# A change to a kernel

A Trainium2 kernel in raw Bass. Each change is traced through the code before it is run; then its result is given, and at the end why.

## The inputs

From the reference program:

~~~python
kernel_name = 'mk_seq_preln_d1_jaxref_r8_b95a69'
~~~

The reference program's inputs, by name, type and shape:

~~~text
L0_attn_x: float32 [4, 512, 128]
L0_attn_ln_g: float32 [128]
L0_attn_ln_b: float32 [128]
L0_attn_W_in: float32 [128, 512]
L0_attn_conv_w: float32 [256, 4]
L0_attn_conv_b: float32 [256]
L0_attn_W_xp: float32 [256, 40]
L0_attn_W_dt: float32 [8, 256]
L0_attn_b_dt: float32 [256]
L0_attn_A_log: float32 [256, 16]
L0_attn_D_param: float32 [256]
L0_attn_W_out: float32 [256, 128]
L0_attn_res_scale: float32 [1]
L0_ffn_t_emb: float32 [4, 128]
L0_ffn_sw1: float32 [128, 256]
L0_ffn_sb1: float32 [256]
L0_ffn_sw3: float32 [128, 256]
L0_ffn_sb3: float32 [256]
L0_ffn_sw2: float32 [256, 128]
L0_ffn_sb2: float32 [128]
L0_ffn_w1: float32 [8, 128, 128]
L0_ffn_b1: float32 [8, 128]
L0_ffn_w2: float32 [8, 128, 128]
L0_ffn_b2: float32 [8, 128]
~~~

## The kernel

This version passes the check below. Parts that the changes do not touch are left out, as marked.

~~~python
import concourse.bass as bass
from concourse import mybir
from contextlib import ExitStack
SEQS, T, D = 4, 512, 128
E, N, R, TAPS = 256, 16, 8, 4
HALF = 2
CH = T // 128
EXPERTS, CLASS = 8, T // 8
HID = 256
VECS = 2 + 5 * HALF + EXPERTS
VECS1 = 2 + 2 * HALF
EPS = 1e-5
# ... lines 13 to 74 stand in the diff
def classes_of(e):
    return [next(j for j in range(8) if experts_of(j)[k] == e) for k in range(2)]
def build(nc, x, ln_g, ln_b, W_in, conv_w, conv_b, W_xp, W_dt, b_dt, A_log, D_param, W_out, res_scale,
          sw1, sb1, sw3, sb3, sw2, sb2, w1, b1, w2, b2, route, out):
    f32, bf16 = mybir.dt.float32, mybir.dt.bfloat16
    ALU, ACT = mybir.AluOpType, mybir.ActivationFunctionType
    USES = bank_uses()
    bc_scratch = nc.dram_tensor("bc_scratch", (SEQS, N, 2, T), f32, kind="Internal").ap()
    with ExitStack() as ctx:
        def sb(name, shape, dt=f32):
            return ctx.enter_context(nc.sbuf_tensor(name, shape, dt))
        def ps(name, shape):
            return ctx.enter_context(nc.psum_tensor(name, shape, f32))
        def sem(name):
            return ctx.enter_context(nc.semaphore(name))
        ident = sb("ident", [128, 128])
        vec_rows, vec_rows2 = sb("vec_rows", [VECS1, 128]), sb("vec_rows2", [VECS - VECS1, 128])
        cols = sb("cols", [128, VECS])
        g_col, b_col = cols[:, 0:1], cols[:, 1:2]
        cb_col, dtb_col, d_col, sb1_col, sb3_col = (cols[:, 2 + 2 * i:4 + 2 * i] for i in range(5))
        b1_col = cols[:, 12:VECS]
        w_in = sb("w_in", [128, 2 * E])
        w_conv = sb("w_conv", [128, TAPS, E])
        xp_in = sb("xp_in", [128, HALF, R + 2 * N])
        w_xp = sb("w_xp", [128, HALF, ROWS])
        w_dt = sb("w_dt", [ROWS, E])
        a_log, a_exp, a_neg = sb("a_log", [128, HALF, N]), sb("a_exp", [128, HALF, N]), sb("a_neg", [128, HALF, N])
        w_out = sb("w_out", [128, HALF, D])
        rs_col = sb("rs_col", [128, 1])
        w_s1, w_s3, w_s2 = sb("w_s1", [128, HID]), sb("w_s3", [128, HID]), sb("w_s2", [128, HALF, D])
# ... lines 105 to 115 stand in the diff
        bexp, brelu, bln, bcor = (sb(n, [128, HALF, T]) for n in ("bexp", "brelu", "bln", "bcor"))
        dt, wdt = sb("dt", [128, 2, HALF, T]), sb("wdt", [128, 2, HALF, T])
        bcbc = sb("bcbc", [128, RING * STATES, 2, T])
        decay_sb = sb("decay_sb", [128, DECAYS - 2, T])
        drive = sb("drive", [128, DRIVES, HALF, T])
        h = sb("h", [128, 2, HALF, T])
        hc = sb("hc", [128, HCS, HALF, T])
        xn = hc[:, 0:2].rearrange("p r h t -> p (r h t)").rearrange("p (b c d) -> p b c d", b=SEQS, c=CH)
        yd, yg = sb("yd", [128, HALF, T]), sb("yg", [128, HALF, T])
        taps = yd[:, :, :].rearrange("p h t -> p (h t)").rearrange("p (e k) -> p e k", k=TAPS)
        w_e2 = yg[:, :, :].rearrange("p h t -> p (h t)").rearrange("p (e c) -> p e c", e=EXPERTS)
        x1, x1b = sb("x1", [128, CH, D]), sb("x1b", [128, CH, D])
        xn2, xT = sb("xn2", [128, CH, D]), sb("xT", [128, T])
        hs1, hs = sb("hs1", [128, HALF, T]), yd
        he = sb("he", [128, EXPERTS, 2 * CLASS])
        fo = hs1[:, 0]
        res = sb("res", [128, 2, CH, D])
        decay_ps = [ps(f"decay{i}", [128, T]) for i in range(2)]
        decay = [decay_sb[:, i, :] for i in range(DECAYS - 2)] + [bk[:, :] for bk in decay_ps]
        yacc = ps("yacc", [128, HALF, T])
        bank = [ps(f"bank{i}", [128, T]) for i in range(BANKS)]
        early = [yacc[:, 0, :], yacc[:, 1, :], decay_ps[1][:, :]]
        x_in = [sem(f"x_in{b}") for b in range(SEQS)]
        in_vecs, in_vecs2, in_w_in, in_w_mid, in_w_scan, in_w_ffn = (
            sem(n) for n in ("in_vecs", "in_vecs2", "in_w_in", "in_w_mid", "in_w_scan", "in_w_ffn"))
# ... lines 141 to 148 stand in the diff
        bcbc_in = [sem(f"bcbc_in{i}") for i in range(RING)]
        babs_ok, brelu_ok, bexp_ok, bln_ok = (sem(n) for n in ("babs_ok", "brelu_ok", "bexp_ok", "bln_ok"))
        bcor_ok, bcor2_ok, bsum_ok, dt_ok, wdt_ok = (sem(n) for n in ("bcor_ok", "bcor2_ok", "bsum_ok", "dt_ok", "wdt_ok"))
        filled = sem("filled")
        freed = [sem(f"freed{i}") for i in range(BANKS)]
        decay_ok, drive_ok, scan_ok, hc_ok, yacc_ok = (
            sem(n) for n in ("decay_ok", "drive_ok", "scan_ok", "hc_ok", "yacc_ok"))
        yd_ok, yg_ok, x1_ok, x1b_ok, xn2_ok, xT_ok = (sem(n) for n in ("yd_ok", "yg_ok", "x1_ok", "x1b_ok", "xn2_ok", "xT_ok"))
        hs1_ok, hs_ok, he_ok, fo_ok, res_ok = (sem(n) for n in ("hs1_ok", "hs_ok", "he_ok", "fo_ok", "res_ok"))
        stored = sem("stored")
        def tokens(v):
# ... lines 160 to 166 stand in the diff
                                 op=ALU.add).then_inc(bsum_ok, halves)
            elif s == "dt":
                eng.wait_ge(bln_ok, done)
                eng.wait_ge(bsum_ok, done)
                on.tensor_tensor(out=dt[:, b % 2, hfs], in0=bln[:, hfs, :], in1=brelu[:, hfs, :],
                                 op=ALU.add).then_inc(dt_ok, halves)
            else:
                eng.wait_ge(dt_ok, done)
                if b == 0:
                    eng.wait_ge(u2_ok, 2)
                on.tensor_tensor(out=wdt[:, b % 2, hfs], in0=dt[:, b % 2, hfs], in1=u2[:, b % 2, hfs],
                                 op=ALU.mult).then_inc(wdt_ok, halves)
        def gate(eng, on, b):
            eng.wait_ge(yd_ok, 2 * (b + 1))
            if b == 0:
                eng.wait_ge(e2h_ok, 1)
            if b >= 1:
                eng.wait_ge(x1_ok, b)
            on.tensor_tensor(out=yg[:, :, :], in0=yd[:, :, :], in1=gz[:, b % 2], op=ALU.mult).then_inc(yg_ok, 1)
        def drives(g):
            return g + 2
        block = ctx.enter_context(nc.Block())
        @block.sync
        def _(sp):
            for b in range(SEQS):
                for jj in range(2):
                    sp.dma_start(xin[64 * jj:64 * jj + 64, b], tokens(x[b])[jj]).then_inc(x_in[b], 16)
                if b == 0:
                    sp.dma_start(w_in[:, :], W_in).then_inc(in_w_in, 16)
                    sp.dma_start(taps.rearrange("p e k -> p (e k)"),
# ... lines 197 to 219 left out
            for item in order("SP"):
# ... lines 221 to 232 left out
                if item[0] == "store":
                    b = item[1]
# ... lines 235 to 237 left out
            sp.wait_ge(stored, 32 * SEQS)
        @block.gpsimd
        def _(pool):
            chain, tt = [0], nc.gpsimd.tensor_tensor
            def link(ins):
                chain[0] += 1
                ins.then_inc(pool_chain, 1)
                pool.wait_ge(pool_chain, chain[0])
# ... lines 246 to 265 stand in the diff
                    pool.wait_ge(wdt_ok, 2 * (b + 1))
                if g % STATES == 0:
                    pool.wait_ge(bcbc_in[g // STATES % RING], 16 * (g // STATES // RING + 1))
                if g >= DRIVES:
                    pool.wait_ge(scan_ok, 2 * (g - DRIVES + 1))
                nc.gpsimd.tensor_tensor(out=drive[:, g % DRIVES], in0=wdt[:, b % 2],
                                        in1=bcbc[:, g % (RING * STATES), 0, :].unsqueeze(1).broadcast_to([128, HALF, T]),
                                        op=ALU.mult).then_inc(drive_ok, 1)
            for item in order("POOL"):
                s, b = item[0], item[1]
                if s == "unit":
                    g = N * b + item[2]
                    if g == 0:
                        pool.wait_ge(bcbc_in[0], 16)
                        for hf in range(HALF):
                            pool.wait_ge(wdt_ok, hf + 1)
                            nc.gpsimd.tensor_tensor(out=drive[:, 0, hf], in0=wdt[:, 0, hf], in1=bcbc[:, 0, 0, :],
                                                    op=ALU.mult).then_inc(drive_ok, 1)
                        for ahead in range(1, LEAD):
                            unit(ahead)
                    if g + LEAD < N * SEQS:
# ... lines 287 to 310 stand in the diff
                    if b >= 1:
                        pool.wait_ge(res_ok, b)
                    tt(out=x1b[:, :, :], in0=x1[:, :, :], in1=bias_tok[:, :, :], op=ALU.add).then_inc(x1b_ok, 1)
        @block.scalar
        def _(act):
            fn = nc.scalar.activation
# ... lines 317 to 320 left out
            def full(step, b):
                u = USES[step, b]
                act.wait_ge(filled, u + 1)
                return bank[u % BANKS], u % BANKS
            def log_exp():
                nc.scalar.preload_act_table_set("natural_log_exp_and_others")
            def decays(g):
                b, n = divmod(g, N)
                for hf in range(HALF):
# ... lines 330 to 336 left out
                    if r >= DECAYS:
                        act.wait_ge(scan_ok, r - DECAYS + 1)
                    fn(decay[r % DECAYS], dt[:, b % 2, hf, :], ACT.Exp,
                       scale=a_neg[:, hf, n:n + 1]).then_inc(decay_ok, 1)
            for item in order("ACT"):
                s, b = item[0], item[1]
                if s == "unit":
                    g = N * b + item[2]
                    if g == 0:
                        act.wait_ge(aneg_ok, 1)
                        for ahead in range(LEAD):
                            decays(ahead)
                    if g + LEAD < N * SEQS:
# ... lines 350 to 367 stand in the diff
                    act.wait_ge(xnT_ok, b + 1)
                    act.sem_inc(freed[k], 1)
                elif s in ("u0", "u1"):
                    m, k = full(s, b)
                    hf = int(s[1])
# ... lines 373 to 380 stand in the diff
                    m, k = full(s, b)
                    hf = int(s[1])
                    if b >= 2:
# ... lines 384 to 391 stand in the diff
                    act.wait_ge(small_ok, b + 1)
                    act.sem_inc(freed[k], 1)
                elif s in ("soft", "relu", "exp", "ln"):
                    for hfs in ([slice(0, 1), slice(1, 2)] if b == 0 else [slice(0, HALF)]):
                        halves, done = hfs.stop - hfs.start, 2 * b + hfs.stop
                        if s in ("soft", "relu"):
                            for hf in range(hfs.start, hfs.stop):
                                m, k = full(f"dt{hf}", b)
                                if b >= 1:
                                    act.wait_ge(bcor2_ok, 2 * b)
# ... lines 402 to 410 left out
                        if s in ("soft", "ln"):
                            act.wait_ge(bexp_ok, done)
                            fn(bln[:, hfs, :], bexp[:, hfs, :], ACT.Ln, bias=1.0).then_inc(bln_ok, halves)
                        if s == "soft":
                            act.wait_ge(brelu_ok, hfs.stop)
                            act.sem_inc(freed[k], 1)
                elif s == "tr2":
                    m, k = full(s, b)
                    fn(xT[:, :], m[:, :], ACT.Identity).then_inc(xT_ok, 1)
                    act.wait_ge(xT_ok, b + 1)
                    act.sem_inc(freed[k], 1)
                elif s in ("s0", "s1"):
# ... lines 423 to 430 stand in the diff
                    m, k = full(s, b)
                    for i in range(4):
# ... lines 433 to 440 stand in the diff
                    m, k = full(s, b)
                    fn(fo[:, :], m[:, :], ACT.Identity).then_inc(fo_ok, 1)
                    act.wait_ge(fo_ok, b + 1)
                    act.sem_inc(freed[k], 1)
        @block.tensor
        def _(pe):
            mm = nc.tensor.matmul
            def take(step, b):
                u = USES[step, b]
                if u >= BANKS:
                    pe.wait_ge(freed[u % BANKS], u // BANKS)
                return bank[u % BANKS]
            def accumulate(g):
# ... lines 454 to 457 left out
                for hf in range(HALF):
                    ins = mm(yacc[:, hf, :], ident[:, :], hc[:, g % HCS, hf], start=(n == 0), stop=(n == N - 1))
                ins.then_inc(yacc_ok, 1)
            for item in order("PE"):
                s, b = item[0], item[1]
                if s == "unit":
                    n = item[2]
                    g = N * b + n
                    if g == 0:
                        pe.wait_ge(xnT_ok, SEQS)
                    if n >= 1:
# ... lines 469 to 475 stand in the diff
                    pe.wait_ge(in_vecs, 16 * 4)
                    nc.tensor.transpose(take(s, b)[:, 0:VECS1], vec_rows[:, :], ident[0:VECS1, 0:VECS1]).then_inc(filled, 1)
                elif s == "cols2":
                    pe.wait_ge(in_vecs2, 16 * 4)
                    rows = VECS - VECS1
                    nc.tensor.transpose(take(s, b)[:, 0:rows], vec_rows2[:, :], ident[0:rows, 0:rows]).then_inc(filled, 1)
                elif s == "bias":
                    pe.wait_ge(in_w_ffn, 16 * 10)
                    m = take(s, b)
                    for c in range(CH):
# ... lines 486 to 513 stand in the diff
                        ins.then_inc(filled, 1)
                elif s in ("z0", "z1"):
                    m = take(s, b)
                    hf = int(s[1])
                    mm(m[:, :], w_in[:, E + hf * 128:E + (hf + 1) * 128], xnT[:, b, TAPS - 1:],
                       start=True, stop=True).then_inc(filled, 1)
                elif s == "xd":
                    m = take(s, b)
                    if b == 0:
                        pe.wait_ge(xpw_ok, 3 * HALF)
                    pe.wait_ge(u2_ok, 2 * (b + 1))
                    for hf in range(HALF):
                        ins = mm(m[0:ROWS, :], w_xp[:, hf, :], u2[:, b % 2, hf], start=(hf == 0), stop=(hf == 1))
# ... lines 527 to 535 left out
                elif s == "wo":
                    m = take(s, b)
                    pe.wait_ge(yg_ok, b + 1)
                    for c in range(CH):
                        for hf in range(HALF):
                            ins = mm(m[:, c * D:(c + 1) * D], yg[:, hf, c * 128:(c + 1) * 128], w_out[:, hf, :],
                                     start=(hf == 0), stop=(hf == 1))
                    ins.then_inc(filled, 1)
                elif s == "tr2":
                    m = take(s, b)
                    pe.wait_ge(xn2_ok, CH * (b + 1))
                    for c in range(CH):
                        ins = nc.tensor.transpose(m[:, c * 128:(c + 1) * 128], xn2[:, c, :], ident[:, :])
                    ins.then_inc(filled, 1)
                elif s in ("s0", "s1", "g0", "g1"):
                    m = take(s, b)
                    hf = int(s[1])
                    pe.wait_ge(xT_ok, b + 1)
                    w = w_s1 if s[0] == "s" else w_s3
                    mm(m[:, :], w[:, hf * 128:(hf + 1) * 128], xT[:, :], start=True, stop=True).then_inc(filled, 1)
                elif s in ("eu0", "eu1"):
                    m = take(s, b)
                    for i in range(4):
                        e = 4 * int(s[2]) + i
                        for k, j in enumerate(classes_of(e)):
                            ins = mm(m[:, i * 128 + k * CLASS:i * 128 + (k + 1) * CLASS], w_e1[:, e, :],
                                     xT[:, j * CLASS:(j + 1) * CLASS], start=True, stop=True)
                    ins.then_inc(filled, 1)
# ... lines 564 to 582 stand in the diff
                    for c in range(CH):
                        ins = nc.tensor.transpose(m[:, c * 128:(c + 1) * 128], fo[:, c * 128:(c + 1) * 128], ident[:, :])
                    ins.then_inc(filled, 1)
        @block.vector
        def _(dve):
            v = nc.vector
            def full(step, b):
                u = USES[step, b]
                dve.wait_ge(filled, u + 1)
                return bank[u % BANKS], u % BANKS
            def stats(src, stat, mv, stat_ok, mv_ok, b):
                for c in range(CH):
                    v.bn_stats(out=stat[:, b, c, :], in_=src[:, c, :]).then_inc(stat_ok, 1)
# ... lines 596 to 601 stand in the diff
                v.tensor_scalar(bcor[:, hfs, :], bexp[:, hfs, :], 1.0, 1.0, ALU.add, ALU.subtract).then_inc(bcor_ok, halves)
                dve.wait_ge(bcor_ok, done)
                v.tensor_tensor(out=bcor[:, hfs, :], in0=bexp[:, hfs, :], in1=bcor[:, hfs, :],
                                op=ALU.subtract).then_inc(bcor2_ok, halves)
            for item in order("DVE"):
                s, b = item[0], item[1]
                if s == "unit":
                    n = item[2]
                    g = N * b + n
                    if g > 0:
                        dve.wait_ge(drive_ok, drives(g))
                    for hf in range(HALF):
# ... lines 614 to 617 left out
                        v.tensor_tensor_scan(h[:, g % 2, hf, :], decay[r % DECAYS], drive[:, g % DRIVES, hf], 0.0,
                                             ALU.mult, ALU.add).then_inc(scan_ok, 1)
                    dve.wait_ge(scan_ok, 2 * g + 2)
                    if g % STATES == 0:
                        dve.wait_ge(bcbc_in[g // STATES % RING], 16 * (g // STATES // RING + 1))
                    if g == 0:
                        dve.wait_ge(early_ok, SEQS - 1)
                    if g >= HCS:
                        dve.wait_ge(yacc_ok, g - HCS + 1)
                    v.tensor_tensor(out=hc[:, g % HCS], in0=h[:, g % 2],
                                    in1=bcbc[:, g % (RING * STATES), 1, :].unsqueeze(1).broadcast_to([128, HALF, T]),
                                    op=ALU.mult).then_inc(hc_ok, 1)
# ... lines 630 to 684 stand in the diff
                    dve.wait_ge(bias_ok, 1)
                    dve.sem_inc(freed[k], 1)
                    v.tensor_scalar(w_e2h[:, :, :], w_e2, 0.5, None, ALU.mult).then_inc(e2h_ok, 1)
                elif s == "soft":
                    for hf in range(HALF):
# ... lines 690 to 698 stand in the diff
                        dve.wait_ge(yg_ok, b)
                    for hf in range(HALF):
                        v.scalar_tensor_tensor(out=yd[:, hf].rearrange("p (j i) -> p j i", j=8),
                                               in0=u2[:, b % 2, hf].rearrange("p (i j) -> p j i", j=8),
# ... lines 703 to 710 stand in the diff
                    if b >= 1:
                        dve.wait_ge(xn2_ok, CH * b)
                        dve.wait_ge(x1b_ok, b)
                    v.scalar_tensor_tensor(out=x1[:, :, :].rearrange("p c d -> p (c d)"), in0=m[:, :], scalar=rs_col[:, :],
                                           in1=xin[:, b].rearrange("p c d -> p (c d)"),
                                           op0=ALU.mult, op1=ALU.add).then_inc(x1_ok, 1)
                    dve.wait_ge(x1_ok, b + 1)
# ... lines 718 to 723 stand in the diff
                    dve.wait_ge(hs1_ok, 2 * b + hf + 1)
                    v.scalar_tensor_tensor(out=hs[:, hf], in0=m[:, :], scalar=sb3_col[:, hf:hf + 1], in1=hs1[:, hf],
                                           op0=ALU.add, op1=ALU.mult).then_inc(hs_ok, 1)
                    dve.wait_ge(hs_ok, 2 * b + hf + 1)
                    dve.sem_inc(freed[k], 1)
                elif s == "bt":
                    m, k = full(s, b)
# ... lines 731 to 765 left out
~~~

## The check

Each version is built for the chip and then run in the instruction-level simulator with its race detector on. The run must end, and the outputs must be finite and agree with the reference within bounds. A version can fail by a data race, a semaphore race, a deadlock, NaN or inf, wrong values, a read of memory that it has not written, or a refusal by the build. The simulator fills memory that was never written with NaN and refuses most reads of bytes that still belong to an earlier tile. The race detector takes semaphore waits and drains, with what follows from them, as order. Queue order serves between TensorE's matmuls and transposes, except in the row-tile case below; on another engine it does not order a compute instruction's write after an earlier compute instruction's read, whatever the distance. It also counts as data races, when nothing orders them, two engines on one PSUM bank and 32-partition quadrant, reads included; two matmuls from different row tiles of one tiling mode into one bank and quadrant; and two Pool instructions in which different Q7 cores both read or both write the same 16 partitions, the cores being counted from each operand's start partition. A wait on an engine's compute instruction covers its earlier compute instructions. Most reads of SBUF or PSUM bytes last written under another tensor's name are refused, padding included.

## Change 1, to the kernel above

~~~diff
--- before.py
+++ after.py
@@ -13,62 +13,75 @@
 KEEP = T + TAPS - 1
 STATES = 2
 RING = 4
-WARM = 16
+WARM2 = 14
+WARM = 7
 DECAYS, DRIVES, HCS, BANKS = 8, 4, 3, 4
 LEAD = 2
 AHEAD = 6
 ROW_DT, ROWS = 2 * N, 2 * N + R
 FIRST = {
     "PE": [("warm", 0), ("cols", 0), ("tr1", 0), ("u0a", 0), ("u0b", 0), ("u1a", 0), ("u1b", 0), ("z0", 0), ("z1", 0),
-           ("xd", 0), ("tr1_1", 0), ("dt", 0), ("tr1_2", 0), ("tr1_3", 0)],
-    "ACT": [("cols", 0), ("xn", 0), ("tr1", 0), ("u0", 0), ("u1", 0), ("z0", 0), ("z1", 0), ("log_exp", 0), ("xd", 0),
+           ("xd", 0), ("tr1", 1), ("dt", 0), ("tr1", 2), ("tr1", 3)],
+    "ACT": [("cols", 0), ("tr1", 0), ("a_exp", 0), ("u0", 0), ("u1", 0), ("z0", 0), ("z1", 0), ("log_exp", 0), ("xd", 0),
             ("soft", 0)],
-    "DVE": [("ln1", 0), ("weights", 0), ("cols", 0), ("ln1", 1), ("ln1", 2), ("ln1", 3), ("xres", 0),
-            ("xn", 1), ("xn", 2), ("xn", 3), ("tr1_1", 0), ("tr1_2", 0), ("tr1_3", 0), ("soft", 0)],
-    "POOL": [("fac1", 0), ("fac1", 1)],
+    "DVE": [("ln1", 0), ("xn", 0), ("w_conv", 0), ("w_xp", 0), ("ln1", 1), ("ln1", 2), ("ln1", 3), ("a_neg", 0),
+            ("xn", 1), ("xn", 2), ("xn", 3), ("tr1", 1), ("tr1", 2), ("tr1", 3), ("soft", 0)],
+    "POOL": [("fac1", 0), ("fac1", 1), ("facr", 0)],
     "SP": [("bc_out", 0)],
 }
 EARLY = {
     "PE": {8: ["cols2"], 9: ["bias"]},
-    "DVE": {1: ["xres1"], 2: ["xres2"], 3: ["xres3"], 10: ["cols2"], 11: ["bias"]},
+    "DVE": {1: ["xres0"], 2: ["xres1"], 3: ["xres2"], 4: ["xres3"], 10: ["cols2"], 11: ["bias"]},
     "ACT": {}, "POOL": {}, "SP": {},
 }
 PROJ = {
-    "PE": {0: ["u0a"], 1: ["u0b"], 2: ["u1a"], 3: ["u1b"], 5: ["z0", "z1"], 6: ["xd"], 7: ["dt"]},
-    "ACT": {4: ["u0", "u1"], 6: ["z0", "z1"], 7: ["xd"], 8: ["relu", "exp"], 9: ["ln"]},
-    "DVE": {9: ["cor"]},
-    "POOL": {10: ["sum"], 11: ["dt"], 12: ["wdt"]},
-    "SP": {7: ["bc_out"]},
+    "PE": {0: ["u0a"], 1: ["u0b"], 2: ["u1a"], 3: ["u1b"], 4: ["z0", "z1"], 6: ["xd"], 7: ["dt"]},
+    "ACT": {6: ["u0", "u1", "z0", "z1", "log_exp"], 8: ["xd"], 9: ["relu", "exp"], 10: ["ln"], 11: ["one"]},
+    "DVE": {},
+    "POOL": {11: ["cor"], 12: ["sum", "dt"], 13: ["wdt"]},
+    "SP": {9: ["bc_out"]},
 }
 FFN = {
-    "PE": {0: ["y"], 4: ["wo"], 8: ["tr2"], 10: ["s0", "s1"], 11: ["g0", "g1"], 12: ["eu0", "eu1"], 13: ["fo0"],
-           14: ["fo1"], 15: ["fo2"], 20: ["bt"]},
-    "ACT": {9: ["tr2"], 11: ["s0", "s1"], 13: ["eu0", "eu1"], 16: ["fo"]},
-    "DVE": {0: ["y"], 5: ["wo"], 6: ["ln2"], 8: ["xn2"], 12: ["g0", "g1"], 21: ["bt"]},
-    "POOL": {1: ["gate"], 7: ["fac2"], 9: ["x1b"]},
-    "SP": {21: ["store"]},
+    "PE": {0: ["y"], 5: ["wo"], 9: ["tr2"], 10: ["s0", "s1"], 11: ["g0", "g1"], 12: ["eu0", "eu1"], 14: ["fo0"],
+           15: ["fo1"], 16: ["fo2"], 20: ["bt"]},
+    "ACT": {9: ["xn2"], 11: ["tr2"], 12: ["silu"], 13: ["s0", "s1"], 14: ["gelu"], 15: ["eu0", "eu1"], 16: ["log_exp"],
+            19: ["fo"]},
+    "DVE": {1: ["y"], 6: ["wo"], 7: ["ln2"], 13: ["g0", "g1"], 22: ["bt"]},
+    "POOL": {3: ["gate"], 9: ["fac2"], 10: ["x1b"]},
+    "SP": {23: ["store"]},
 }
-OPENS = {"cols": ["cols"], "cols2": ["cols2"], "bias": ["bias"], "tr1": ["tr1"], "u0a": ["u0"], "u1a": ["u1"], "z0": ["z0"], "z1": ["z1"],
-         "xd": ["xd"], "dt": ["dt0", "dt1"], "wo": ["wo"], "tr2": ["tr2"], "s0": ["s0"], "s1": ["s1"], "g0": ["g0"],
-         "g1": ["g1"], "eu0": ["eu0"], "eu1": ["eu1"], "fo0": ["fo"], "bt": ["bt"]}
+LATE = ("fo0", "fo1", "fo2", "fo", "bt", "store")
+LAST = {
+    "PE": [("y", 3), ("fo0", 2), ("fo1", 2), ("fo2", 2), ("wo", 3), ("bt", 2), ("warm", 3), ("tr2", 3), ("s0", 3), ("s1", 3),
+           ("eu0", 3), ("g0", 3), ("g1", 3), ("eu1", 3), ("fo0", 3), ("fo1", 3), ("fo2", 3), ("bt", 3)],
+    "ACT": [("fo", 2), ("silu", 3), ("tr2", 3), ("s0", 3), ("s1", 3), ("gelu", 3), ("eu0", 3), ("eu1", 3), ("fo", 3)],
+    "DVE": [("y", 3), ("gate", 3), ("wo", 3), ("ln2", 3), ("bt", 2), ("xn2", 3), ("g0", 3), ("g1", 3), ("bt", 3)],
+    "POOL": [("fac2", 3), ("x1b", 3)],
+    "SP": [("store", 2), ("store", 3)],
+}
+OPENS = {"u0a": ["u0"], "u1a": ["u1"], "dt": ["dt0", "dt1"], "fo0": ["fo"],
+         **{s: [s] for s in ("cols", "cols2", "bias", "tr1", "z0", "z1", "xd", "wo", "tr2", "s0", "s1", "g0", "g1", "eu0",
+                             "eu1", "bt")}}
 def order(engine):
+    last = SEQS - 1
     yield from FIRST[engine]
     for b in range(SEQS):
         for n in range(N):
             yield ("unit", b, n)
             if b == 0:
                 yield from ((s, 0) for s in EARLY[engine].get(n, []))
+            if b < last:
+                yield from ((s, b + 1) for s in PROJ[engine].get(n, []))
             if b > 1:
                 yield from ((s, b - 2) for s in FFN[engine].get(n + N, []))
             if b > 0:
-                yield from ((s, b - 1) for s in FFN[engine].get(n, []))
-            if b < SEQS - 1:
-                yield from ((s, b + 1) for s in PROJ[engine].get(n, []))
-    for n in range(2 * N):
-        yield from ((s, SEQS - 2) for s in FFN[engine].get(n + N, []))
-        yield from ((s, SEQS - 1) for s in FFN[engine].get(n, []))
+                yield from ((s, b - 1) for s in FFN[engine].get(n, []) if b < last or s not in LATE)
+    for n in range(N, 2 * N):
+        yield from ((s, last - 1) for s in FFN[engine].get(n, []) if s not in LATE)
+    yield from LAST[engine]
 def bank_uses():
-    names = [(name, item[1]) for item in order("PE") if item[0] in OPENS for name in OPENS[item[0]]]
+    names = [(name, item[1]) for item in order("PE")
+             if item[0] in OPENS and (item[0] != "tr1" or item[1] == 0) for name in OPENS[item[0]]]
     return {name: u for u, name in enumerate(names)}
 def experts_of(j):
     return [(11 * j + 7919 * k) % EXPERTS for k in range(2)]
@@ -105,11 +118,13 @@
         w_e1, w_e2h = sb("w_e1", [128, EXPERTS, 128]), sb("w_e2h", [128, EXPERTS, 128])
         bias_rows, route_sb = sb("bias_rows", [EXPERTS + 1, D]), sb("route_sb", [EXPERTS + 1, CH, 128])
         bias_tok = sb("bias_tok", [128, CH, D])
-        k_eps, k_mhalf, k_one, k_mone = (sb(n, [128, SEQS, CH]) for n in ("k_eps", "k_mhalf", "k_one", "k_mone"))
+        minus_one = sb("minus_one", [128, 1])
+        k_mhalf, k_one = sb("k_mhalf", [128, SEQS, CH]), sb("k_one", [128, SEQS, CH])
         xin = sb("xin", [128, SEQS, CH, D])
         stat1, stat2 = sb("stat1", [128, SEQS, CH, 6]), sb("stat2", [128, SEQS, CH, 6])
         mv1, mv2 = sb("mv1", [128, SEQS, CH, 2]), sb("mv2", [128, SEQS, CH, 2])
-        tiny = sb("tiny", [128, 16, SEQS, CH])
+        both, inv1, scale_r, shift_r, nmean2, inv2, shift2 = (
+            sb(n, [128, SEQS, CH]) for n in ("both", "inv1", "scale_r", "shift_r", "nmean2", "inv2", "shift2"))
         xnT = sb("xnT", [128, SEQS, KEEP])
         u2, gz = sb("u2", [128, 2, HALF, T]), sb("gz", [128, 2, HALF, T])
         small = sb("small", [ROWS, 2, T])
@@ -141,8 +156,9 @@
         const_ok, pad_ok, conv_ok, xpw_ok = (sem(n) for n in ("const_ok", "pad_ok", "conv_ok", "xpw_ok"))
         a_ok, aneg_ok, e2h_ok, bias_ok, cols_ok = (sem(n) for n in ("a_ok", "aneg_ok", "e2h_ok", "bias_ok", "cols_ok"))
         cols2_ok, early_ok, warm_ok = (sem(n) for n in ("cols2_ok", "early_ok", "warm_ok"))
-        stat1_ok, mv1_ok, fac1_ok, facr_ok, stat2_ok, mv2_ok, fac2_ok = (
-            sem(n) for n in ("stat1_ok", "mv1_ok", "fac1_ok", "facr_ok", "stat2_ok", "mv2_ok", "fac2_ok"))
+        stat1_ok, mv1_ok, fac1_ok, facr_ok, stat2_ok, mv2_ok, fac2_ok, var1_ok, var2_ok, one_ok = (
+            sem(n) for n in ("stat1_ok", "mv1_ok", "fac1_ok", "facr_ok", "stat2_ok", "mv2_ok", "fac2_ok", "var1_ok",
+                             "var2_ok", "one_ok"))
         pool_chain = sem("pool_chain")
         xn_ok, xres_ok, xnT_ok, u2_ok, gz_ok = (sem(n) for n in ("xn_ok", "xres_ok", "xnT_ok", "u2_ok", "gz_ok"))
         small_ok, bc_out = sem("small_ok"), sem("bc_out")
@@ -160,7 +176,11 @@
             return v.rearrange("(i c jj) d -> jj i c d", c=CH, jj=2)
         def softplus_end(eng, on, s, b, hfs=slice(0, HALF)):
             halves, done = hfs.stop - hfs.start, 2 * b + hfs.stop
-            if s == "sum":
+            if s == "cor":
+                eng.wait_ge(one_ok, b)
+                on.tensor_tensor(out=bcor[:, hfs, :], in0=bexp[:, hfs, :], in1=bcor[:, hfs, :],
+                                 op=ALU.subtract).then_inc(bcor2_ok, halves)
+            elif s == "sum":
                 eng.wait_ge(bcor2_ok, done)
                 eng.wait_ge(brelu_ok, done)
                 on.tensor_tensor(out=brelu[:, hfs, :], in0=brelu[:, hfs, :], in1=bcor[:, hfs, :],
@@ -246,20 +266,13 @@
             pool.dma_start(xp_in[:, :, :], W_xp.rearrange("(h p) r -> p h r", p=128)).then_inc(in_w_mid, 16)
             pool.dma_start(w_dt[ROW_DT:ROWS, :], W_dt).then_inc(in_w_mid, 16)
             pool.dma_start(a_log[:, :, :], A_log.rearrange("(h p) n -> p h n", p=128)).then_inc(in_w_scan, 16)
-            nc.gpsimd.memset(k_eps[:, :, :], EPS)
             nc.gpsimd.memset(k_mhalf[:, :, :], -0.5)
             nc.gpsimd.memset(k_one[:, :, :], 1.0)
-            nc.gpsimd.memset(k_mone[:, :, :], -1.0)
+            nc.gpsimd.memset(minus_one[:, :], -1.0)
             link(nc.gpsimd.memset(ident[:, :], 0.0))
             nc.gpsimd.affine_select(out=ident[:, :], in_=ident[:, :], compare_op=ALU.not_equal, fill=1.0, base=0,
                                     pattern=[[-1, 128]], channel_multiplier=1).then_inc(const_ok, 1)
             nc.gpsimd.memset(xnT[:, :, 0:TAPS - 1], 0.0).then_inc(pad_ok, 1)
-            def factors(mv, seqs, k):
-                f = [tiny[:, k + i, seqs, :] for i in range(8)]
-                link(tt(out=f[0], in0=mv[:, seqs, :, 1], in1=k_eps[:, seqs, :], op=ALU.add))
-                link(tt(out=f[1], in0=f[0], in1=k_mhalf[:, seqs, :], op=ALU.pow))
-                link(tt(out=f[2], in0=mv[:, seqs, :, 0], in1=k_mone[:, seqs, :], op=ALU.mult))
-                return f
             def unit(g):
                 b, n = divmod(g, N)
                 if n == 0:
@@ -287,24 +300,24 @@
                         unit(g + LEAD)
                 elif s == "fac1":
                     seqs = slice(0, 1) if b == 0 else slice(1, SEQS)
-                    pool.wait_ge(mv1_ok, CH if b == 0 else CH * SEQS)
-                    f = factors(mv1, seqs, 0)
-                    link(tt(out=f[3], in0=f[1], in1=f[1], op=ALU.mult))
-                    link(tt(out=f[4], in0=f[3], in1=mv1[:, seqs, :, 1], op=ALU.mult))
-                    link(tt(out=f[5], in0=f[4], in1=k_eps[:, seqs, :], op=ALU.add))
-                    link(tt(out=f[6], in0=f[5], in1=k_mhalf[:, seqs, :], op=ALU.pow))
-                    link(tt(out=f[7], in0=f[6], in1=f[1], op=ALU.mult))
-                    tt(out=tiny[:, 12, seqs, :], in0=f[7], in1=f[2], op=ALU.mult).then_inc(fac1_ok, 1)
-                    tt(out=tiny[:, 13, seqs, :], in0=f[1], in1=k_one[:, seqs, :], op=ALU.add)
-                    tt(out=tiny[:, 14, seqs, :], in0=f[1], in1=f[2], op=ALU.mult).then_inc(facr_ok, 1)
-                elif s in ("sum", "dt", "wdt") and b > 0:
+                    pool.wait_ge(var1_ok, 2 * seqs.stop)
+                    tt(out=both[:, seqs, :], in0=both[:, seqs, :], in1=k_mhalf[:, seqs, :], op=ALU.pow).then_inc(fac1_ok, 1)
+                elif s == "facr":
+                    link(tt(out=inv1[:, :, :], in0=inv1[:, :, :], in1=k_mhalf[:, :, :], op=ALU.pow))
+                    tt(out=scale_r[:, :, :], in0=inv1[:, :, :], in1=k_one[:, :, :], op=ALU.add)
+                    tt(out=shift_r[:, :, :], in0=inv1[:, :, :], in1=mv1[:, :, :, 0], op=ALU.mult).then_inc(facr_ok, 1)
+                elif s in ("cor", "sum", "dt", "wdt"):
                     softplus_end(pool, nc.gpsimd, s, b)
-                elif s == "gate" and b < SEQS - 1:
+                elif s == "gate":
                     gate(pool, nc.gpsimd, b)
                 elif s == "fac2":
-                    pool.wait_ge(mv2_ok, CH * (b + 1))
-                    f = factors(mv2, slice(b, b + 1), 8)
-                    tt(out=f[3], in0=f[1], in1=f[2], op=ALU.mult).then_inc(fac2_ok, 1)
+                    pool.wait_ge(var2_ok, 2 * (b + 1))
+                    raised = tt(out=inv2[:, b, :], in0=inv2[:, b, :], in1=k_mhalf[:, b, :], op=ALU.pow)
+                    if b == SEQS - 1:
+                        raised.then_inc(fac2_ok, 1)
+                    else:
+                        link(raised)
+                        tt(out=shift2[:, b, :], in0=inv2[:, b, :], in1=nmean2[:, b, :], op=ALU.mult).then_inc(fac2_ok, 1)
                 elif s == "x1b":
                     if b == 0:
                         pool.wait_ge(bias_ok, 1)
@@ -350,18 +363,32 @@
                         decays(g + LEAD)
                 elif s == "log_exp":
                     log_exp()
+                elif s == "silu":
+                    nc.scalar.preload_act_table_set("silu_and_others")
+                elif s == "gelu":
+                    nc.scalar.preload_act_table_set("gelu_and_others")
                 elif s == "cols":
+                    m, k = full(s, b)
+                    fn(cols[:, 0:VECS1], m[:, 0:VECS1], ACT.Identity).then_inc(cols_ok, 1)
+                    act.wait_ge(cols_ok, 1)
+                    act.sem_inc(freed[k], 1)
+                elif s == "a_exp":
                     act.wait_ge(in_w_scan, 16)
                     fn(a_exp[:, :, :], a_log[:, :, :], ACT.Exp).then_inc(a_ok, 1)
-                elif s == "xn":
-                    act.wait_ge(fac1_ok, 1)
-                    for c in range(CH):
-                        ins = fn(xn[:, b, c, :], xin[:, b, c, :], ACT.Identity,
-                                 scale=tiny[:, 7, b, c:c + 1], bias=tiny[:, 12, b, c:c + 1])
-                    ins.then_inc(xn_ok, 1)
+                elif s == "xn2":
+                    act.wait_ge(fac2_ok, b + 1)
+                    if b >= 1:
+                        act.wait_ge(xT_ok, b)
+                    for c in range(CH):
+                        fn(xn2[:, c, :], x1[:, c, :], ACT.Identity, scale=inv2[:, b, c:c + 1],
+                           bias=shift2[:, b, c:c + 1]).then_inc(xn2_ok, 1)
+                elif s == "one":
+                    act.wait_ge(bsum_ok, 2 * b)
+                    fn(bcor[:, :, :], bexp[:, :, :], ACT.Identity, bias=1.0).then_inc(bcor_ok, 2)
+                    act.wait_ge(bcor_ok, 2 * (b + 1))
+                    fn(bcor[:, :, :], bcor[:, :, :], ACT.Identity, bias=minus_one[:, :]).then_inc(one_ok, 1)
                 elif s == "tr1":
                     m, k = full("tr1", b)
-                    act.wait_ge(cols_ok, 1)
                     fn(xnT[:, b, TAPS - 1:].rearrange("p (i j) -> p j i", j=8),
                        m[:, :].rearrange("p (j i) -> p j i", j=8), ACT.Identity,
                        scale=g_col, bias=b_col).then_inc(xnT_ok, 1)
@@ -373,8 +400,6 @@
                     if b >= 2:
                         act.wait_ge(yd_ok, 2 * (b - 1))
                     fn(u2[:, b % 2, hf], m[:, :], ACT.Silu, bias=cb_col[:, hf:hf + 1]).then_inc(u2_ok, 1)
-                    if b > 0 and hf == 1:
-                        log_exp()
                     act.wait_ge(u2_ok, 2 * b + hf + 1)
                     act.sem_inc(freed[k], 1)
                 elif s in ("z0", "z1"):
@@ -384,8 +409,6 @@
                         act.wait_ge(yg_ok, b - 1)
                     fn(gz[:, b % 2, hf].rearrange("p (j i) -> p j i", j=8),
                        m[:, :].rearrange("p (i j) -> p j i", j=8), ACT.Silu).then_inc(freed[k], 1)
-                    if b > 0 and hf == 1:
-                        log_exp()
                 elif s == "xd":
                     m, k = full(s, b)
                     fn(small[:, b % 2], m[0:ROWS, :], ACT.Identity).then_inc(small_ok, 1)
@@ -423,8 +446,6 @@
                     m, k = full(s, b)
                     hf = int(s[1])
                     fn(hs1[:, hf], m[:, :], ACT.Silu, bias=sb1_col[:, hf:hf + 1]).then_inc(hs1_ok, 1)
-                    if hf == 1 and b < SEQS - 1:
-                        log_exp()
                     act.wait_ge(hs1_ok, 2 * b + hf + 1)
                     act.sem_inc(freed[k], 1)
                 elif s in ("eu0", "eu1"):
@@ -433,8 +454,6 @@
                         e = 4 * int(s[2]) + i
                         ins = fn(he[:, e, :], m[:, i * 128:(i + 1) * 128], ACT.Gelu, bias=b1_col[:, e:e + 1])
                     ins.then_inc(he_ok, 1)
-                    if s == "eu1" and b < SEQS - 1:
-                        log_exp()
                     act.wait_ge(he_ok, 2 * b + int(s[2]) + 1)
                     act.sem_inc(freed[k], 1)
                 elif s == "fo":
@@ -469,7 +488,9 @@
                         accumulate(g - 1)
                 elif s == "warm":
                     pe.wait_ge(const_ok, 1)
-                    for i in range(WARM):
+                    if b > 0:
+                        pe.wait_ge(scan_ok, 2 * N * SEQS)
+                    for i in range(WARM if b == 0 else WARM2):
                         ins = mm(decay_ps[0][:, 0:128], ident[:, :], ident[:, :], start=True, stop=True)
                     ins.then_inc(warm_ok, 1)
                 elif s == "cols":
@@ -486,28 +507,21 @@
                         ins = mm(m[:, c * D:(c + 1) * D], route_sb[:, c, :], bias_rows[:, :], start=True, stop=True)
                     ins.then_inc(filled, 1)
                 elif s == "tr1":
-                    m = take(s, b)
-                    if b == 0:
-                        pe.wait_ge(const_ok, 1)
+                    m = take(s, b) if b == 0 else early[b - 1]
                     pe.wait_ge(xn_ok, b + 1)
                     for c in range(CH):
                         ins = nc.tensor.transpose(m[:, c * 128:(c + 1) * 128], xn[:, b, c, :], ident[:, :])
-                    ins.then_inc(filled, 1)
-                elif s in ("tr1_1", "tr1_2", "tr1_3"):
-                    q = int(s[4:])
-                    pe.wait_ge(xn_ok, q + 1)
-                    for c in range(CH):
-                        ins = nc.tensor.transpose(early[q - 1][:, c * 128:(c + 1) * 128], xn[:, q, c, :], ident[:, :])
-                    ins.then_inc(early_ok, 1)
+                    ins.then_inc(filled if b == 0 else early_ok, 1)
                 elif s in ("u0a", "u0b", "u1a", "u1b"):
                     hf = int(s[1])
                     m = take(s[:2], b) if s[2] == "a" else bank[USES[s[:2], b] % BANKS]
                     if s == "u0a":
                         if b == 0:
-                            pe.wait_ge(conv_ok, 1)
                             pe.wait_ge(pad_ok, 1)
                         pe.wait_ge(xnT_ok, b + 1)
                     for k in ((0, 1) if s[2] == "a" else (2, 3)):
+                        if b == 0 and hf == 0:
+                            pe.wait_ge(conv_ok, k + 1)
                         ins = mm(m[:, :], w_conv[:, k, hf * 128:(hf + 1) * 128], xnT[:, b, k:k + T],
                                  start=(k == 0), stop=(k == TAPS - 1))
                     if s[2] == "b":
@@ -564,19 +578,20 @@
                 elif s == "fo0":
                     m = take("fo", b)
                     pe.wait_ge(hs_ok, 2 * (b + 1))
-                    mm(m[:, :], w_s2[:, 0, :], hs[:, 0], start=True, stop=False)
-                elif s == "fo1":
+                    for hf in range(HALF):
+                        mm(m[:, :], w_s2[:, hf, :], hs[:, hf], start=(hf == 0), stop=False)
+                elif s in ("fo1", "fo2"):
                     m = bank[USES["fo", b] % BANKS]
-                    pe.wait_ge(he_ok, 2 * (b + 1))
+                    part = int(s[2])
+                    pe.wait_ge(he_ok, 2 * b + part)
                     if b == 0:
                         pe.wait_ge(e2h_ok, 1)
-                    for e in range(EXPERTS):
+                    for e in range(4 * part - 4, 4 * part):
                         for k, j in enumerate(classes_of(e)):
-                            mm(m[:, j * CLASS:(j + 1) * CLASS], w_e2h[:, e, :],
-                               he[:, e, k * CLASS:(k + 1) * CLASS], start=False, stop=False)
-                elif s == "fo2":
-                    m = bank[USES["fo", b] % BANKS]
-                    mm(m[:, :], w_s2[:, 1, :], hs[:, 1], start=False, stop=True).then_inc(filled, 1)
+                            ins = mm(m[:, j * CLASS:(j + 1) * CLASS], w_e2h[:, e, :], he[:, e, k * CLASS:(k + 1) * CLASS],
+                                     start=False, stop=(e == EXPERTS - 1 and k == 1))
+                    if s == "fo2":
+                        ins.then_inc(filled, 1)
                 elif s == "bt":
                     m = take(s, b)
                     pe.wait_ge(fo_ok, b + 1)
@@ -596,6 +611,7 @@
                 for c in range(CH):
                     dve.wait_ge(stat_ok, CH * b + c + 1)
                     v.bn_aggr(out=mv[:, b, c, :], in_=stat[:, b, c, :]).then_inc(mv_ok, 1)
+                dve.wait_ge(mv_ok, CH * (b + 1))
             def correction(b, hfs=slice(0, HALF)):
                 halves, done = hfs.stop - hfs.start, 2 * b + hfs.stop
                 dve.wait_ge(bexp_ok, done)
@@ -630,55 +646,52 @@
                 elif s == "ln1":
                     dve.wait_ge(x_in[b], 32)
                     stats(xin[:, b], stat1, mv1, stat1_ok, mv1_ok, b)
-                elif s == "weights":
+                    v.tensor_scalar(both[:, b, :], mv1[:, b, :, 1], 1.0 + EPS, EPS * EPS, ALU.mult, ALU.add).then_inc(var1_ok, 1)
+                    v.tensor_scalar(inv1[:, b, :], mv1[:, b, :, 1], EPS, None, ALU.add).then_inc(var1_ok, 1)
+                elif s == "w_conv":
                     dve.wait_ge(in_w_in, 32)
                     for k in range(TAPS):
-                        ins = v.tensor_tensor(out=w_conv[:, k, :], in0=w_in[:, 0:E], in1=taps[:, :, k], op=ALU.mult)
-                    ins.then_inc(conv_ok, 1)
+                        v.tensor_tensor(out=w_conv[:, k, :], in0=w_in[:, 0:E], in1=taps[:, :, k],
+                                        op=ALU.mult).then_inc(conv_ok, 1)
+                elif s == "w_xp":
                     dve.wait_ge(in_w_mid, 32)
                     for hf in range(HALF):
                         rows = w_xp[:, hf, 0:ROW_DT].rearrange("p (n k) -> p n k", k=2)
                         v.tensor_copy(rows[:, :, 0], xp_in[:, hf, R:R + N]).then_inc(xpw_ok, 1)
                         v.tensor_copy(rows[:, :, 1], xp_in[:, hf, R + N:R + 2 * N]).then_inc(xpw_ok, 1)
                         v.tensor_copy(w_xp[:, hf, ROW_DT:ROWS], xp_in[:, hf, 0:R]).then_inc(xpw_ok, 1)
+                elif s == "a_neg":
                     dve.wait_ge(a_ok, 1)
                     v.tensor_scalar(a_neg[:, :, :], a_exp[:, :, :], -1.0, None, ALU.mult).then_inc(aneg_ok, 1)
-                elif s == "cols":
-                    m, k = full(s, b)
-                    v.tensor_copy(cols[:, 0:VECS1], m[:, 0:VECS1]).then_inc(cols_ok, 1)
-                    dve.wait_ge(cols_ok, 1)
-                    dve.sem_inc(freed[k], 1)
                 elif s == "cols2":
                     m, k = full(s, b)
                     v.tensor_copy(cols[:, VECS1:VECS], m[:, 0:VECS - VECS1]).then_inc(cols2_ok, 1)
                     dve.wait_ge(cols2_ok, 1)
                     dve.sem_inc(freed[k], 1)
                 elif s == "xn":
-                    dve.wait_ge(fac1_ok, 2)
-                    for c in range(CH):
-                        ins = v.tensor_scalar(xn[:, b, c, :], xin[:, b, c, :], tiny[:, 7, b, c:c + 1],
-                                              tiny[:, 12, b, c:c + 1], ALU.mult, ALU.add)
+                    dve.wait_ge(fac1_ok, min(b, 1) + 1)
+                    for c in range(CH):
+                        ins = v.tensor_scalar(xn[:, b, c, :], xin[:, b, c, :], mv1[:, b, c, 0:1], both[:, b, c:c + 1],
+                                              ALU.subtract, ALU.mult)
                     ins.then_inc(xn_ok, 1)
-                elif s in ("tr1_1", "tr1_2", "tr1_3"):
+                elif s == "tr1":
+                    dve.wait_ge(cols_ok, 1)
+                    dve.wait_ge(early_ok, b)
+                    v.tensor_scalar(xnT[:, b, TAPS - 1:].rearrange("p (i j) -> p j i", j=8),
+                                    early[b - 1].rearrange("p (j i) -> p j i", j=8), g_col, b_col,
+                                    ALU.mult, ALU.add).then_inc(xnT_ok, 1)
+                elif s in ("xres0", "xres1", "xres2", "xres3"):
                     q = int(s[4:])
-                    dve.wait_ge(early_ok, q)
-                    v.tensor_scalar(xnT[:, q, TAPS - 1:].rearrange("p (i j) -> p j i", j=8),
-                                    early[q - 1].rearrange("p (j i) -> p j i", j=8), g_col, b_col,
-                                    ALU.mult, ALU.add).then_inc(xnT_ok, 1)
-                elif s in ("xres", "xres1", "xres2", "xres3"):
-                    q = int(s[4:] or 0)
-                    dve.wait_ge(facr_ok, min(q, 1) + 1)
-                    dve.wait_ge(xn_ok, q + 1)
-                    for c in range(CH):
-                        v.tensor_scalar(xin[:, q, c, :], xin[:, q, c, :], tiny[:, 13, q, c:c + 1],
-                                        tiny[:, 14, q, c:c + 1], ALU.mult, ALU.add).then_inc(xres_ok, 1)
+                    dve.wait_ge(facr_ok, 1)
+                    for c in range(CH):
+                        v.tensor_scalar(xin[:, q, c, :], xin[:, q, c, :], scale_r[:, q, c:c + 1], shift_r[:, q, c:c + 1],
+                                        ALU.mult, ALU.subtract).then_inc(xres_ok, 1)
                 elif s == "xn2":
                     dve.wait_ge(fac2_ok, b + 1)
-                    if b >= 1:
-                        dve.wait_ge(xT_ok, b)
-                    for c in range(CH):
-                        v.tensor_scalar(xn2[:, c, :], x1[:, c, :], tiny[:, 9, b, c:c + 1],
-                                        tiny[:, 11, b, c:c + 1], ALU.mult, ALU.add).then_inc(xn2_ok, 1)
+                    dve.wait_ge(xT_ok, b)
+                    for c in range(CH):
+                        v.tensor_scalar(xn2[:, c, :], x1[:, c, :], mv2[:, b, c, 0:1], inv2[:, b, c:c + 1],
+                                        ALU.subtract, ALU.mult).then_inc(xn2_ok, 1)
                 elif s == "bias":
                     m, k = full(s, b)
                     v.tensor_copy(bias_tok[:, :, :].rearrange("p c d -> p (c d)"), m[:, :]).then_inc(bias_ok, 1)
@@ -690,9 +703,6 @@
                         correction(b, slice(hf, hf + 1))
                         for step in ("sum", "dt", "wdt"):
                             softplus_end(dve, v, step, b, slice(hf, hf + 1))
-                elif s == "cor":
-                    dve.wait_ge(bsum_ok, 2 * b)
-                    correction(b)
                 elif s == "y":
                     dve.wait_ge(yacc_ok, N * (b + 1))
                     if b >= 1:
@@ -703,8 +713,8 @@
                                                scalar=d_col[:, hf:hf + 1],
                                                in1=yacc[:, hf, :].rearrange("p (i j) -> p j i", j=8),
                                                op0=ALU.mult, op1=ALU.add).then_inc(yd_ok, 1)
-                    if b == SEQS - 1:
-                        gate(dve, v, b)
+                elif s == "gate":
+                    gate(dve, v, b)
                 elif s == "wo":
                     m, k = full(s, b)
                     dve.wait_ge(xres_ok, CH * (b + 1))
@@ -718,6 +728,8 @@
                     dve.sem_inc(freed[k], 1)
                 elif s == "ln2":
                     stats(x1, stat2, mv2, stat2_ok, mv2_ok, b)
+                    v.tensor_scalar(inv2[:, b, :], mv2[:, b, :, 1], EPS, None, ALU.add).then_inc(var2_ok, 1)
+                    v.tensor_scalar(nmean2[:, b, :], mv2[:, b, :, 0], -1.0, None, ALU.mult).then_inc(var2_ok, 1)
                 elif s in ("g0", "g1"):
                     m, k = full(s, b)
                     hf = int(s[1])
~~~

### Trace

1. Hunks in order.
- Schedules: FIRST, EARLY, PROJ, FFN rewritten; new LATE, LAST; OPENS compacted; `order()` and `bank_uses()` changed.
- Buffers: `tiny`, `k_eps`, `k_mone` go; `minus_one`, `both`, `inv1`, `scale_r`, `shift_r`, `nmean2`, `inv2`, `shift2` come (a few hundred bytes).
- Semaphores: `var1_ok`, `var2_ok`, `one_ok`.
- `softplus_end`: new "cor" for Pool.
- Pool: `fac1`, `facr`, `fac2` rewritten.
- ACT: `cols`, `a_exp`, `xn2`, `one`, table preloads.
- PE: second `warm`; `tr1` for 1..3 into `early`; `conv_ok` per tap; fo split by halves of experts.
- DVE: the statistics end with variance terms; `w_conv`, `w_xp`, `a_neg` split; `xres` loses its `xn_ok` wait; gate, xn2 for sequence 3.

2. Norm arithmetic. Before, f7 = r·(r²·var+eps)^-0.5 with r = (var+eps)^-0.5, which is (var+eps·var+eps²)^-0.5. Now `both` = var·(1+EPS)+EPS² raised to -0.5: equal. `xres` = xin·(r+1) − mean·r, as before. `fac1` waits `var1_ok` 2, then 8; each `ln1` gives 2. The `mv_ok` wait at the end of `stats` orders the reads of mv. Closed.

3. `xres` writes `xin` in place after DVE's `xn` read it, and `dve.wait_ge(xn_ok, q + 1)` is gone. Queue order on DVE does not serve here. But DVE's `tr1` for 3 does `dve.wait_ge(early_ok, b)`, early_ok 3 comes from PE after `pe.wait_ge(xn_ok, b + 1)` = 4, and xn_ok 4 covers all of DVE's xn reads. `xres0` comes after that, at unit 1. Closed.

4. Softplus correction. ACT "ln" at 10 waits `bexp_ok`, so "one" at 11 reads finished `bexp`. For b=1 it waits bsum_ok 2 (DVE's soft), writes `bcor` and raises bcor_ok from 2 to 4, then waits 4. `bias=minus_one[:, :]` was set before Pool's linked ident memset, so before const_ok, which reaches ACT through PE's filled. Pool's "cor" waits one_ok 1. Increments by DVE and ACT to bcor_ok are separated by bsum_ok. Closed.

5. `filled` order. Does another bank fill between fo0's take and fo2's fill? fo0 is at 14, fo2 at 16, that is unit 0 of the next sequence, where PROJ now comes first: u0a takes a bank there but u0b fills only at unit 1. So take fo, take u0, fill fo, fill u0. Consistent. `tr1` for 1..3 is left out of the uses and increments `early_ok`. Closed.

6. Ring of four banks, middle trip. Takes: fo, u0, u1, z0, z1, bt, wo, xd, dt0, dt1, tr2, s0, s1, g0, g1, eu0, eu1. PE stops at 4 for bt until u0 is freed by ACT at 6. ACT at 6 issues decays for unit 8, which needs scan 4; DVE's hc of unit 6 needs only accumulate 3, issued at PE unit 4. So DVE gets there. eu0 at PE 12 needs s0 freed at ACT 13, which needs scan 11; DVE's hc of 12 needs accumulate 9, issued at PE 10. z0's `yg_ok` comes from Pool's gate at 3. No cycle seen.

7. y at DVE 1: unit 1's hc write needs yacc_ok 16b−1, already issued by PE at the preceding unit 15. Then y waits yacc_ok 16b, from PE's y at 0. No cycle.

8. Aliases over the moved steps. `hs1, hs = sb("hs1", [128, HALF, T]), yd`: hs is yd, and no hunk alters it. Writers: DVE's y (`.then_inc(yd_ok, 1)`) and DVE's g0/g1 (`out=hs[:, hf]`). Readers: gate, and PE's fo0, which now reads both halves: `mm(m[:, :], w_s2[:, hf, :], hs[:, hf], ...)`. What keeps y(b+1) off hs until fo0(b) has read it? In a middle trip, fo0(0) is at PE unit 14 of b=1 and y(1) at PE unit 0 of b=2; DVE's y(1) waits yacc_ok 32, raised by PE after fo0(0), so the read is covered. fo1 and fo2 no longer read hs. Closed for sequences 0 and 1.

9. The last trip. At b=3, `if b < last or s not in LATE` drops fo0, fo1, fo2 of sequence 2, since "fo0" is in LATE. The g0/g1 of sequence 2 are not in LATE and stay at DVE unit 13, so hs(2) sits in yd from then on. LAST for PE begins `("y", 3), ("fo0", 2), ("fo1", 2)`. LAST for DVE begins `("y", 3), ("gate", 3)`.
PE's y(3) must issue accumulate(63), because `n >= 1` handles only g−1; its branch is left out, but yacc_ok reaches 64 nowhere else. fo0(2) is issued after it. DVE's y(3) runs `dve.wait_ge(yacc_ok, N * (b + 1))` = 64 and `dve.wait_ge(yg_ok, b)` = 3, then writes `yd[:, hf]` for both halves. yacc_ok 64 covers PE only up to accumulate(63), before fo0(2). yg_ok 3 comes from Pool's gate(2) at unit 3 of b=3, long before.

10. Does the reverse order hold, so that fo0(2) at least waits? It waits hs_ok 6, from g1(2) before y(3); its bank take waits for g0(2)'s bank to be freed, also before. So PE's reads of hs[:, 0] and hs[:, 1] and DVE's writes of the same bytes start from the same moment, with no semaphore between them in either direction. The 128 partitions × 512 columns coincide. This holds on every schedule; the data may also come out wrong, with sequence 3's y in place of hs(2).

11. Remaining places. `warm` 3 writes decay_ps[0] after `scan_ok` 128, when every decay has been read: closed. ACT xn2 into `xn2` waits xT_ok b, so PE's tr2 has read it: closed. Preloads only set a table; the Trainium skill states that a pass of the back end puts a load before every activation that needs one, so Exp between "gelu" and "log_exp" stays right. fo(2) into hs1[:, 0] precedes s0(3) on ACT, and PE's bt(2) comes before PE's s0(3): closed.

12. Weighing. No earlier fault was found in start-up, bank counts or semaphores. The fault met is the tail: moving fo0(2) behind y(3) on PE loses the yacc_ok cover that kept DVE's y off the buffer shared by hs and yd. An unordered PE read against a DVE write of SBUF is forecast, reported as a data race before any comparison of values.

Verdict before the run: it fails with a data race (chance of passing: 5 in 100).

### Result

The version failed with a data race.

~~~text
RaceCondition: Single-core race (core 0)
WRITE(yd) without proper synchronization with prior op READ(yd) which is PE instruction #354, but this WRITE is only synchronized with PE instructions through #353.
Prior Instruction I-1552 :  PE Matmult wait:S[hs_ok]>=6 out=[dt.float32@bank0_set:[[512, 128], [1, 512]]] in=[dt.float32@yd_set:[[1024, 128], [1, 512]], dt.float32@w_s2_set:[[256, 128], [1, 128]]] start_tensor_calc=True stop_tensor_calc=False tile_size=(128, 128) tile_position=(0, 0) 
Current Instruction I-2492 : DVE TensorScalarPtr wait:S[yg_ok]>=3 out=[dt.float32@yd_set:[[1024, 128], [1, 512]]] in=[dt.float32@u2_set+1024:[[2048, 128], [1, 8], [8, 64]], dt.float32@cols_set+6:[[20, 128], [1, 1]], dt.float32@yacc_set:[[1024, 128], [1, 8], [8, 64]]] op0=AluOpType.mult reverse0=False op1=AluOpType.add reverse1=False apply_transpose=False is_tensor_scalar_addr=False is_scalar_tensor_tensor=True is_tensor_tensor_scan=False negate_second_output=False  update:S[yd_ok]++1
~~~

## Trying a fix

Steps 9 and 10 found it: the read of `yd_set` waiting `hs_ok` 6 into `bank0_set` is `fo0` of sequence 2; the write waiting `yg_ok` 3 is sequence 3's `y`. PE #353 stops short of read #354. `fo0` must precede PE's `y`.

~~~diff
--- before.py
+++ after.py
@@ -53,5 +53,5 @@
 LATE = ("fo0", "fo1", "fo2", "fo", "bt", "store")
 LAST = {
-    "PE": [("y", 3), ("fo0", 2), ("fo1", 2), ("fo2", 2), ("wo", 3), ("bt", 2), ("warm", 3), ("tr2", 3), ("s0", 3), ("s1", 3),
+    "PE": [("fo0", 2), ("y", 3), ("fo1", 2), ("fo2", 2), ("wo", 3), ("bt", 2), ("warm", 3), ("tr2", 3), ("s0", 3), ("s1", 3),
            ("eu0", 3), ("g0", 3), ("g1", 3), ("eu1", 3), ("fo0", 3), ("fo1", 3), ("fo2", 3), ("bt", 3)],
     "ACT": [("fo", 2), ("silu", 3), ("tr2", 3), ("s0", 3), ("s1", 3), ("gelu", 3), ("eu0", 3), ("eu1", 3), ("fo", 3)],
~~~

Both `hs` reads now precede the matmuls that raise `yacc_ok` to 64, so DVE's existing wait covers them. `y` opens no counted bank, so `USES` and `filled` keep their order. The new risk is a cycle, but `hs_ok` 6 and the bank taken come from DVE's unit 13, which needs no accumulate of `y`. A second fault in the tail, never reached before, remains possible; none was found. Chance of passing: 90 in 100.

The patched version passed the check.

The run confirms that `fo0` of sequence 2 ahead of PE's `y` removes the race in the simulator's order; the patched version was not run on a chip. The patch cures the fault, since `yacc_ok` 64 now comes after both reads of `hs`. It gives up one piece of the change: DVE's last `y` can no longer start ahead of those two matmuls. `fo1` and `fo2` keep their new places. The try's "must" is too strong: a wait in DVE's last `y` on a semaphore raised after `fo0`'s reads would also order the write.

## Why change 1 failed

A write needs order after another engine's earlier read of the same bytes; the check's rules ask for it and the message reports its absence. Before the change, `FFN` gave `fo0` and `fo2` of sequence 2 at entries 13 and 15, ahead of PE's final `y`, so DVE's wait on `yacc_ok` covered both reads. The Trainium skill's architecture page calls unsynchronised access by parallel engines a real hazard, so a chip is exposed: `fo0` could read y in place of `hs`.

The trace in hindsight. One detail of step 9 is false: `fo2` of sequence 2 is entry 16 of `FFN`, so the tail loop's `if s not in LATE` drops it, not the filter at b=3; nothing turns on it. Step 8's lists of writers and readers leave out `taps`, another view of `yd`, which a start-up DMA writes and `w_conv` reads; nothing turns on that either. Steps 8 to 10 decided it, and they hold apart from these two details. Recounted: `yacc_ok` 16·4 = 64, `hs_ok` 2·3 = 6, `yg_ok` 3; the message shows the last two. Step 9 infers from a left-out branch that PE's `y` issues the last accumulate, and the patch rests on the same inference; the patched version's pass agrees with it. Step 6 needs the left-out decay index. That pass also settles the doubts about start-up, bank turns and the softplus correction for the simulator.

To carry over. When a schedule change moves a read behind the instruction whose semaphore guards reuse of a buffer, aliased or not, check that the next writer's waits still cover that read, especially in a separately written tail.
